# A change to a kernel

A Trainium2 kernel in raw Bass. Each change is traced through the code before it is run; then its result is given, and at the end why.

## The inputs

The reference program's inputs, by name, type and shape:

~~~text
x: float32 [4, 512, 512]
ctx_512: float32 [4, 512, 128]
L0_attn_Wq: float32 [512, 512]
L0_attn_Wk: float32 [512, 512]
L0_attn_Wv: float32 [512, 512]
L0_attn_Wo: float32 [512, 512]
L0_attn_gate: float32 [1, 16, 1, 1]
L0_xattn_Wq: float32 [128, 128]
L0_xattn_Wk: float32 [128, 128]
L0_xattn_gamma_raw: float32 []
L0_ffn_w_cls: float32 [64, 512]
L0_ffn_bias: float32 [64]
L0_ffn_w_gate_up: float32 [32, 512, 512]
L0_ffn_w_down: float32 [32, 256, 512]
L1_attn_w_q: float32 [512, 512]
L1_attn_w_k: float32 [512, 512]
L1_attn_w_v: float32 [512, 512]
L1_attn_w_o: float32 [512, 512]
L1_xattn_Wq: float32 [512, 512]
L1_xattn_Wkv_expand: float32 [1024, 128]
L1_xattn_Wout: float32 [512, 512]
L1_ffn_W1: float32 [2048, 512]
L1_ffn_W2: float32 [512, 2048]
L1_ffn_W3: float32 [2048, 512]
~~~

## The kernel

This version passes the check below. Parts that the changes do not touch are left out, as marked.

~~~python
from contextlib import ExitStack, contextmanager
import concourse.bass as bass
from concourse import mybir
ALU = mybir.AluOpType
ACT = mybir.ActivationFunctionType
AX = mybir.AxisListType
F32 = mybir.dt.float32
F32R = mybir.dt.float32r
BF16 = mybir.dt.bfloat16
I32 = mybir.dt.int32
U32 = mybir.dt.uint32
P = 128
B, S, D = 4, 512, 512
T = B * S
NT = S // P
# ... lines 16 to 26 left out
def semaphores(nc):
    taken = []
    def take(name):
        taken.append(nc.alloc_semaphore(name=name))
        return taken[-1]
    yield take
# ... lines 33 to 41 left out
def constants(nc, env):
    with semaphores(nc) as take, ExitStack() as ctx:
        done = take("const_done")
        copied = take("const_copied")
# ... lines 46 to 51 left out
        def _(pool):
            pool.memset(ident[:], 0.0).then_inc(done, 1)
            pool.memset(scratch[:], 0.0).then_inc(done, 1)
            pool.memset(env.minus_half[:], -0.5).then_inc(done, 1)
# ... lines 56 to 81 left out
def load_weights(nc, env, tag, jobs):
    stages = [(n, r) for n, (w, _, _) in enumerate(jobs) for r in range(w.shape[0] // 512)]
    with semaphores(nc) as take, ExitStack() as ctx:
        sem = lambda n: take(f"{tag}_{n}")
# ... lines 86 to 91 left out
        for s, (n, _) in enumerate(stages):
# ... lines 93 to 111 left out
        @block.scalar
        def _(act):
            for u, (s, c) in enumerate(banks):
                n, r = stages[s]
                act.wait_ge(turned, u + 1)
                act.copy(jobs[n][1][:, c, r * 512:(r + 1) * 512], ps[:, u % 8, :]).then_inc(high_done, 1)
        @block.vector
        def _(dve):
            for u, (s, c) in enumerate(banks):
                n, r = stages[s]
                cols = slice(r * 512, (r + 1) * 512)
                dve.wait_ge(high_done, u + 1)
# ... lines 124 to 133 stand in the diff
    body(B - 1, False)
def attention(nc, env, tag, x_in, x_out, wq, wk, wv, wo, gate=None, ctx_in=None, causal=False):
    linear = gate is not None
    KC = NC if ctx_in is None else 1
    with semaphores(nc) as take, ExitStack() as ctx:
        def sb(name, shape, dtype=F32):
# ... lines 140 to 147 stand in the diff
        load_weights(nc, env, f"{tag}_w", [(wq, *wqT), (wk, *wkT), (wv, *wvT), (wo, *woT)])
        NST = 3
        xs = sb("xs", [P, NT, D])
        res = sb("res", [P, 2, D])
        xnT = pair("xnT", [P, NC, S])
        qT, kT = pair("qT", [P, NC, S]), pair("kT", [P, NC, S])
        v_split = sb("v_split", [P, NT, H, VW], F32R)
        qs, ks = sb("qs", [P, NST, S], F32R), sb("ks", [P, NST, S], F32R)
        probs = sb("probs", [P, NT, S])
        probs_hi, probs_lo = sb("probs_hi", [P, NT, S], F32R), sb("probs_lo", [P, NT, S], F32R)
        heads_out = sb("heads_out", [P, NT, D])
        u_sb = sb("u_sb", [P, 2, S])
# ... lines 160 to 165 left out
        if ctx_in is not None:
# ... lines 167 to 179 left out
        NXT = NC + (ctx_in is not None)
        ONES = 3 if linear else 1
        NS = 6 if linear else 4
        xs_in, ctx_loaded = signal("xs_in", 16), signal("ctx_loaded", 16)
        res_in = [signal(f"res_in{i}", 32) for i in range(2)]
        res_out = [signal(f"res_out{i}", 32) for i in range(2)]
        stat, rstd_done, xn_done = signal("stat", 3 * NT), signal("rstd_done", 1), signal("xn_done", NT)
        xT_ready, xT_hi, xT_lo = signal("xT_ready", NXT), signal("xT_hi", NXT), signal("xT_lo", NXT)
        q_ready, q_hi, q_lo = signal("q_ready", 2 * NC), signal("q_hi", 2 * NC), signal("q_lo", 2 * NC)
        rot_mul, rot_done = signal("rot_mul", 4 * NC), signal("rot_done", 2 * NC)
        v_ready, v_hi, v_lo = signal("v_ready", NT), signal("v_hi", NT), signal("v_lo", NT)
        stack_ready, stack_done = signal("stack_ready", 2 * H), signal("stack_done", 2 * H)
        qk_ready, max_done = signal("qk_ready", H * NT), signal("max_done", H * NT)
        kq_ready, exp_done = signal("kq_ready", H * NT), signal("exp_done", H * NT)
        ph_act, ph_dve = signal("ph_act", H * len(PH_ACT)), signal("ph_dve", H * (NT - len(PH_ACT)))
        pl_dve, pl_pool = signal("pl_dve", H * len(PL_DVE)), signal("pl_pool", H * (NT - len(PL_DVE)))
        pv_step, u_done, uT_ready = signal("pv_step", H * NT), signal("u_done", H), signal("uT_ready", H)
        norm = signal("norm", H * NS)
        oT_ready, oT_hi, oT_lo = signal("oT_ready", NC), signal("oT_hi", NC), signal("oT_lo", NC)
        y_ready, y_done = signal("y_ready", NT), signal("y_done", NT)
        sum_done, clip_done, fexp_done, feat_done = (signal(n, 2 * NC) for n in ("sum_done", "clip_done", "fexp_done", "feat_done"))
        kf_ready, kf_done, v_one_done = signal("kf_ready", NC), signal("kf_done", NC), signal("v_one_done", NC)
        mem_ready, mem_done = signal("mem_ready", NC), signal("mem_done", NC)
        mo_ready, mo_step = signal("mo_ready", 2 * NC), signal("mo_step", 6 * NC)
        const_in, ones_done, gates = sem("const_in"), sem("ones_done"), sem("gates")
        reader, bank_of, before = {}, {}, {}
# ... lines 206 to 211 left out
        stage += [(("cT", 0), xT_lo, NXT)] if ctx_in is not None else []
# ... lines 213 to 240 left out
        def low_done(eng, b, h, t):
            sig, ts = (pl_dve, PL_DVE) if t in PL_DVE else (pl_pool, PL_POOL)
            sig.wait(eng, b, h * len(ts) + ts.index(t) + 1)
        def high_done(eng, b, h, t):
            sig, ts = (ph_act, PH_ACT) if t in PH_ACT else (ph_dve, PH_DVE)
            sig.wait(eng, b, h * len(ts) + ts.index(t) + 1)
# ... lines 247 to 255 left out
        def _(sp):
# ... lines 257 to 260 left out
            x_rows = x_in.rearrange("(b t p) d -> b p t d", p=P, t=NT)
            tile_in = x_in.rearrange("(b t p) d -> t b p d", p=P, t=NT)
            tile_out = x_out.rearrange("(b t p) d -> t b p d", p=P, t=NT)
            def load(b):
                sp.dma_start(xs[:], x_rows[bass.ds(b, 1)].rearrange("b p t d -> (b p) t d")).then_inc(xs_in.sem, 16)
                if ctx_in is not None:
                    sp.dma_start(ctx_sb[:], ctx_in.rearrange("(b t p) d -> b p t d", p=P, t=NT)[bass.ds(b, 1)]
                                 .rearrange("b p t d -> (b p) t d")).then_inc(ctx_loaded.sem, 16)
            def store(b, t):
                y_done.wait(sp, b, t + 1)
                sp.dma_start(tile_out[t, bass.ds(b, 1)].rearrange("b p d -> (b p) d"), res[:, t % 2, :]).then_inc(res_out[t % 2].sem, 16)
            def body(b, more):
                if more:
                    xT_ready.wait(sp, b, NXT)
                    load(b + 1)
                for t in range(NT):
                    res_out[t % 2].wait(sp, b, t // 2 * 16)
                    sp.dma_start(res[:, t % 2, :], tile_in[t, bass.ds(b, 1)].rearrange("b p d -> (b p) d")).then_inc(res_in[t % 2].sem, 16)
                    if t >= 1:
                        store(b, t - 1)
                store(b, NT - 1)
# ... lines 282 to 288 stand in the diff
                prev = before[key] if before[key] is not None else last[bank_of[key]]
                sig, n = reader[prev]
                sig.wait(pe, b, n if before[key] is not None else 0)
            def stack(b, h):
                c, j = h // HC, h % HC
                for which, (hi, lo) in (("qs", qT), ("ks", kT)):
                    take(b, (which, h))
                    pe.matmul(bank((which, h)), select(j, which[0] + "_hi"), hi[:, c, :], start=True, stop=False)
                    pe.matmul(bank((which, h)), select(j, which[0] + "_lo"), lo[:, c, :], start=False, stop=True).then_inc(stack_ready.sem, 1)
            def scores_qk(b, h, t):
                if t == 0:
                    stack_done.wait(pe, b, 2 * h + 2)
                take(b, ("qk", h, t))
# ... lines 302 to 308 left out
            def scores_kq(b, h, t):
                take(b, ("kq", h, t))
# ... lines 311 to 322 left out
            def weigh(b, h, t):
                if t == 0:
                    take(b, ("pv", h))
                low_done(pe, b, h, t)
                lo = keys_from(t)
                for part in (probs_hi, probs_lo):
                    mm = pe.matmul(bank(("pv", h), lo, S, VW - 1), v_split[:, t, h, 0:VW - 1], part[:, t, lo:S],
                                   start=t == 0 and part is probs_hi, stop=t == NT - 1 and part is probs_lo, skip_group_check=True)
                mm.then_inc(pv_step.sem, 1)
            def turn_sums(b, h):
                u_done.wait(pe, b, h + 1)
                take(b, ("uT", h))
# ... lines 335 to 338 left out
            def linear_chunk(b, c):
                feat_done.wait(pe, b, 2 * c + 1)
                take(b, ("kf", c))
# ... lines 342 to 346 left out
                take(b, ("mem", c))
# ... lines 348 to 353 left out
                for half in range(2):
                    take(b, ("mo", c, half))
# ... lines 356 to 360 left out
            def body(b, more):
                for c in range(NC):
                    take(b, ("xT", c))
# ... lines 364 to 368 left out
                if ctx_in is not None:
                    take(b, ("cT", 0))
# ... lines 371 to 375 left out
                for which, c in pairs:
                    from_ctx = which == "k" and ctx_in is not None
# ... lines 378 to 380 left out
                    take(b, (which, c))
# ... lines 382 to 385 left out
                for t in range(NT):
                    take(b, ("v", t))
                    for dc in range(KC):
                        mm = split_mm(pe, bank(("v", t)), [p[:, dc, t * P:(t + 1) * P] for p in (xnT if ctx_in is None else cT)],
# ... lines 390 to 412 left out
                for c in range(NC):
                    take(b, ("oT", c))
# ... lines 415 to 417 left out
                for t in range(NT):
                    take(b, ("y", t))
# ... lines 420 to 487 left out
        def _(dve):
            def layernorm(b):
# ... lines 490 to 500 left out
                for t in range(NT):
                    dve.tensor_scalar(xs[:, t, :], xs[:, t, :], mv[:, t, 0:1], rstd[:, t:t + 1],
                                      ALU.subtract, ALU.mult).then_inc(xn_done.sem, 1)
# ... lines 504 to 519 left out
            def normalise(b, h):
# ... lines 521 to 528 left out
                if linear:
                    step(2, dve.tensor_scalar(rsum[:], rsum[:], g_not[:, h:h + 1], None, ALU.mult))
                by = rsum[:].rearrange("p (t o) -> p t o", o=1).to_broadcast([P, NT, HD])
                dve.tensor_tensor(piece_a[:], uT[:, :, 0:HD], by, ALU.mult).then_inc(norm.sem, 1)
                dve.tensor_tensor(piece_b[:], uT[:, :, HD + 1:2 * HD + 1], by, ALU.mult).then_inc(norm.sem, 1)
# ... lines 534 to 540 left out
            def rotate(b, pair):
# ... lines 542 to 547 left out
                for k, (src, table) in enumerate(((first, cosT), (second, sinT), (second, cosT), (first, sinT))):
                    dve.tensor_tensor(tmp[:, k, :], src, table[:, c, :], ALU.mult).then_inc(rot_mul.sem, 1)
# ... lines 550 to 563 left out
            def linear_out(b, c):
# ... lines 565 to 567 left out
                dve.tensor_tensor(mem[:].rearrange("p h w -> p (h w)"), bank(("mem", c), 0, HW), env.blockmask[:], ALU.mult).then_inc(mem_done.sem, 1)
                for half in range(2):
# ... lines 570 to 575 left out
                    dve.tensor_tensor(den[:], den[:], g_sig[:, HC * c:HC * c + HC].rearrange("p (o h) -> p o h", o=1).to_broadcast([P, 2, HC]),
                                      ALU.mult).then_inc(mo_step.sem, 1)
                    mo_step.wait(dve, b, n + 2)
                    dve.tensor_tensor(heads_out[:, 2 * half:2 * half + 2, c * P:(c + 1) * P].rearrange("p t (h w) -> p t h w", w=HD),
                                      mo[:, :, :, 0:HD], den[:].rearrange("p t (h o) -> p t h o", o=1).to_broadcast([P, 2, HC, HD]),
                                      ALU.mult).then_inc(mo_step.sem, 1)
# ... lines 582 to 620 left out
            dve.tensor_scalar(v_split[:, :, :, HD:HD + 1], env.ident[:, 0:NT * H].rearrange("p (t h o) -> p t h o", h=H, o=1), 0.0, 1.0,
                              ALU.mult, ALU.add).then_inc(ones_done, 1)
            if linear:
# ... lines 624 to 629 left out
                dve.tensor_scalar(g_not[:], g_sig[:], -1.0, 1.0, ALU.mult, ALU.add).then_inc(ones_done, 1)
# ... lines 631 to 634 left out
        def _(pool):
            def rstds(b):
                stat.wait(pool, b, 3 * NT)
                pool.tensor_tensor(rstd[:], mv[:, :, 1], env.minus_half[:, 0:NT], ALU.pow).then_inc(rstd_done.sem, 1)
# ... lines 639 to 671 left out
def alloc_consts(nc, env, ctx):
    def sb(name, shape, dtype=F32):
        return ctx.enter_context(nc.sbuf_tensor(name, shape, dtype))
    env.ident, env.ident_r = sb("ident", [P, P]), sb("ident_r", [P, P], F32R)
    env.sel = sb("sel", [P, HC, 7 * HD], F32R)
    env.causal_qk, env.causal_kq = sb("causal_qk", [P, P], F32R), sb("causal_kq", [P, P], F32R)
    env.blockmask = sb("blockmask", [P, HC * (HD + 1)])
    env.minus_half = sb("minus_half", [P, NT])
E_ROUTED, E_ALL, TOPK = 32, 64, 8
CAP = 256
SLOTS = E_ROUTED * CAP
W_SCALE, W_EPS = 1.5, 1e-20
GRAPH_HEADS = 4
GRAPH_TOP = max(1, int(S * 0.3))
GRAPH_SCALE = 1.0 / ((L // GRAPH_HEADS) ** 0.5 * GRAPH_HEADS)
def graph_and_router(nc, env, tag, x_in, x_out, ctx_in, wq, wk, gamma, w_cls, bias, slot_rows, none_row, slots, weights):
    with semaphores(nc) as take, ExitStack() as ctx:
        def sb(name, shape, dtype=F32):
# ... lines 690 to 697 stand in the diff
        w_raw, wc_raw = sb("w_raw", [P, 2, L]), sb("wc_raw", [E_ALL, D])
        cin = sb("cin", [P, NT, L])
        cT, qT, kT = pair("cT", [P, S]), pair("qT", [P, S]), pair("kT", [P, S])
        sim, work = sb("sim", [P, NT, S]), sb("work", [P, NT, S])
        top = sb("top", [P, NT, 8])
        xs, xo, xn = sb("xs", [P, NT, D]), sb("xo", [P, NT, D]), sb("xn", [P, NT, D])
        stats, mv, rstd = sb("stats", [P, NT, 6]), sb("mv", [P, NT, 2]), sb("rstd", [P, NT])
        carrier = sb("carrier", [P, 1])
        pool_carrier = sb("pool_carrier", [P, 1])
        gam = sb("gam", [P, 4])
        xnT = pair("xnT", [P, NC, S])
        bias_sb = sb("bias", [P, E_ALL])
        iota_i, iota = sb("iota_i", [P, E_ALL], I32), sb("iota", [P, E_ALL])
        before, ones = sb("before", [P, P], BF16), sb("ones", [P, P], BF16)
        tri = sb("tri", [P, P])
        logit, expd, score, biased = (sb(n, [P, NT, E_ALL]) for n in ("logit", "expd", "score", "biased"))
        r4 = sb("r4", [P, 6, NT])
        top_v, top_i = sb("top_v", [P, NT, TOPK]), sb("top_i", [P, NT, TOPK], U32)
        choice = sb("choice", [P, NT * TOPK])
        hot = sb("hot", [P, NT, TOPK, E_ALL])
        prod = sb("prod", [P, NT, TOPK, E_ALL])
        mask = sb("mask", [P, NT, E_ROUTED], BF16)
        place = sb("place", [P, NT, E_ROUTED])
        taken = sb("taken", [P, E_ROUTED])
        k8 = sb("k8", [P, 5, NT * TOPK])
        slot_now = sb("slot_now", [P, NT * TOPK], I32)
# ... lines 724 to 728 left out
            return ap.rearrange("p (n o) -> p n o", o=1).to_broadcast([P, n, width])
        def bcast_mid(ap, n):
            return ap.rearrange("p (o w) -> p o w", o=1).to_broadcast([P, n, ap.shape[-1]])
        MASK, ROUTE_STEPS = 11, 39
        in_sem, xs_in, ctx_sem, out_sem = sem("in"), signal("xs_in", 16), signal("ctx_in", 16), signal("x_out", 16)
        prep_pe, prep_act, prep_dve, prep_pool = sem("prep_pe"), sem("prep_act"), sem("prep_dve"), sem("prep_pool")
        turn, hi, lo = signal("turn", 3), signal("hi", 3), signal("lo", 3)
        xt, xhi, xlo = signal("xt", NC), signal("xhi", NC), signal("xlo", NC)
        sim_ready, sim_copied = signal("sim_ready", NT), signal("sim_copied", NT)
        ROUNDS = (GRAPH_TOP - 1) // 8
        maxed, struck = signal("maxed", NT * (ROUNDS + 1)), signal("struck", NT * ROUNDS)
        tanh_done, kept, adj = signal("tanh_done", NT), signal("kept", NT), signal("adj", NT)
# ... lines 741 to 747 stand in the diff
            sp.wait_ge(prep_pool, 4)
            many = slot_rows.rearrange("(p q r) d -> q p (r d)", p=P, r=zeros.shape[1] // D)
            for q in range(ZERO_DMAS):
                sp.dma_start(many[q], zeros[:]).then_inc(zeroed, 16)
            sp.dma_start(none_row, zeros[0:1, 0:D]).then_inc(zeroed, 16)
            sp.dma_start(w_raw[:, 0, :], wq).then_inc(in_sem, 16)
            sp.dma_start(w_raw[:, 1, :], wk).then_inc(in_sem, 16)
            sp.dma_start(wc_raw[:], w_cls).then_inc(in_sem, 16)
            sp.dma_start(bias_sb[:], bias.partition_broadcast(P)).then_inc(in_sem, 16)
            sp.dma_start(gam[:, 0:1], gamma.partition_broadcast(P)).then_inc(in_sem, 16)
            def load(b):
                sp.dma_start(cin[:], ctx_in.rearrange("(b t p) d -> b p t d", p=P, t=NT)[bass.ds(b, 1)]
                             .rearrange("b p t d -> (b p) t d")).then_inc(ctx_sem.sem, 16)
                sp.dma_start(xs[:], x_in.rearrange("(b t p) d -> b p t d", p=P, t=NT)[bass.ds(b, 1)]
                             .rearrange("b p t d -> (b p) t d")).then_inc(xs_in.sem, 16)
            def body(b, more):
                sums.wait(sp, b, 3 * NT)
                sp.dma_start(x_out.rearrange("(b t p) d -> b p t d", p=P, t=NT)[bass.ds(b, 1)]
                             .rearrange("b p t d -> (b p) t d"), xo[:]).then_inc(out_sem.sem, 16)
                if more:
# ... lines 768 to 774 stand in the diff
            pe.wait_ge(in_sem, 80)
            for n in range(2):
                pe.transpose(ps[:, n, 0:P], w_raw[:, n, :], env.ident[:]).then_inc(prep_pe, 1)
            for c in range(NC):
                mm = pe.transpose(ps[:, 2, c * E_ALL:(c + 1) * E_ALL], wc_raw[:, c * P:(c + 1) * P], env.ident[0:E_ALL, 0:E_ALL])
            mm.then_inc(prep_pe, 1)
            pe.wait_ge(prep_dve, 4)
            def body(b, more):
                ctx_sem.wait(pe, b, 16)
                route.wait(pe, b, 0)
                for t in range(NT):
                    mm = pe.transpose(ps[:, 0, t * P:(t + 1) * P], cin[:, t, :], env.ident[:])
                mm.then_inc(turn.sem, 1)
# ... lines 788 to 822 left out
                mm.then_inc(counted.sem, 1)
# ... lines 824 to 849 left out
        def _(dve):
# ... lines 851 to 865 left out
            dve.tensor_scalar(gam[:, 2:3], gam[:, 1:2], 0.25, None, ALU.mult).then_inc(prep_dve, 1)
            dve.tensor_scalar(gam[:, 3:4], gam[:, 1:2], -1.0, 1.0, ALU.mult, ALU.add).then_inc(prep_dve, 1)
            dve.wait_ge(prep_dve, 10)
            def layernorm(b, src, k):
                for t in range(NT):
                    dve.bn_stats(stats[:, t, :], src[:, t, :]).then_inc(stat.sem, 1)
                stat.wait(dve, b, 3 * NT * k + NT)
                dve.memset(carrier[:], 0.0)
                for t in range(NT):
                    dve.bn_aggr(mv[:, t, :], stats[:, t, :]).then_inc(stat.sem, 1)
                stat.wait(dve, b, 3 * NT * k + 2 * NT)
                for t in range(NT):
                    dve.tensor_scalar(mv[:, t, 1:2], mv[:, t, 1:2], EPS, None, ALU.add).then_inc(stat.sem, 1)
                rstd_done.wait(dve, b, k + 1)
                for t in range(NT):
                    dve.tensor_scalar(xn[:, t, :], src[:, t, :], mv[:, t, 0:1], rstd[:, t:t + 1],
                                      ALU.subtract, ALU.mult).then_inc(xn_done.sem, 1)
            def body(b, more):
                for n, dst in enumerate((cT, qT, kT)):
# ... lines 885 to 891 stand in the diff
                    xn_done.wait(dve, b, t + 1)
                    dve.scalar_tensor_tensor(out=xo[:, t, :], in0=xn[:, t, :], scalar=gam[:, 3:4], in1=xs[:, t, :],
                                             op0=ALU.mult, op1=ALU.add).then_inc(sums.sem, 1)
                sim_copied.wait(dve, b, NT)
                adjT.wait(dve, b, 0)
                dve.memset(carrier[:], 0.0)
                for r in range(ROUNDS + 1):
                    src = sim if r == 0 else work
                    for t in range(NT):
                        dve.max(top[:, t, :], src[:, t, :]).then_inc(maxed.sem, 1)
                    maxed.wait(dve, b, NT * (r + 1))
                    dve.memset(carrier[:], 0.0)
# ... lines 904 to 909 left out
                for t in range(NT):
                    tanh_done.wait(dve, b, t + 1)
                    dve.tensor_scalar(sim[:, t, :], sim[:, t, :], top[:, t, last:last + 1], gam[:, 2:3],
                                      ALU.is_ge, ALU.mult).then_inc(kept.sem, 1)
                for t in range(NT):
                    kept.wait(dve, b, t + 1)
                    dve.scalar_tensor_tensor(out=work[:, t, :], in0=work[:, t, :], scalar=1.0, in1=sim[:, t, :],
                                             op0=ALU.add, op1=ALU.mult).then_inc(adj.sem, 1)
# ... lines 918 to 931 left out
            def router(b):
# ... lines 933 to 945 left out
                step(dve.tensor_tensor(score[:], expd[:], bcast_last(r4[:, 2, :], NT, E_ALL), ALU.mult))
# ... lines 947 to 956 left out
                step(dve.tensor_tensor(hot[:].rearrange("p t k e -> p (t k) e"), bcast_mid(iota[:], NT * TOPK),
                                       bcast_last(choice[:], NT * TOPK, E_ALL), ALU.is_equal))
                with nc.allow_low_precision(reason="zeros and ones"):
                    step(dve.tensor_reduce(mask[:], hot[:, :, :, 0:E_ROUTED].rearrange("p t k e -> p t e k"), AX.X, ALU.add), wait=False)
                assert n[0] == MASK
                for t in range(NT):
                    step(dve.tensor_tensor(prod[:, t], hot[:, t], bcast_mid(score[:, t, :], TOPK), ALU.mult), wait=t == NT - 1)
                step(dve.reduce_sum(k8[:, 0, :], prod[:].rearrange("p t k e -> p (t k) e"), AX.X))
                step(dve.reduce_sum(r4[:, 3, :], k8[:, 0, :].rearrange("p (t k) -> p t k", k=TOPK), AX.X))
                step(dve.tensor_scalar(r4[:, 3, :], r4[:, 3, :], W_EPS, None, ALU.add))
                step(dve.reciprocal(r4[:, 4, :], r4[:, 3, :]))
                step(dve.tensor_scalar(r4[:, 4, :], r4[:, 4, :], W_SCALE, None, ALU.mult))
                step(dve.tensor_tensor(k8[:, 0, :].rearrange("p (t k) -> p t k", k=TOPK), k8[:, 0, :].rearrange("p (t k) -> p t k", k=TOPK),
                                       bcast_last(r4[:, 4, :], NT, TOPK), ALU.mult))
                step(dve.tensor_scalar(k8[:, 1, :], choice[:], float(E_ROUTED), None, ALU.is_lt))
                step(dve.tensor_tensor(k8[:, 2, :], k8[:, 0, :], k8[:, 1, :], ALU.mult))
                step(dve.tensor_tensor(k8[:, 0, :], k8[:, 0, :], k8[:, 2, :], ALU.subtract))
                step(dve.reduce_sum(r4[:, 5, :], k8[:, 0, :].rearrange("p (t k) -> p t k", k=TOPK), AX.X))
                step(dve.tensor_scalar(r4[:, 5, :], r4[:, 5, :], 1.0, None, ALU.add))
                step(dve.tensor_tensor(k8[:, 2, :].rearrange("p (t k) -> p t k", k=TOPK), k8[:, 2, :].rearrange("p (t k) -> p t k", k=TOPK),
                                       bcast_last(r4[:, 5, :], NT, TOPK), ALU.mult))
                counted.wait(dve, b, 1)
                step(dve.tensor_tensor(place[:], ps[:, 3, 0:NT * E_ROUTED].rearrange("p (t e) -> p t e", e=E_ROUTED),
                                       bcast_mid(taken[:], NT), ALU.add))
                step(dve.tensor_tensor(taken[:], taken[:], ps[:, 3, NT * E_ROUTED:(NT + 1) * E_ROUTED], ALU.add))
                for t in range(NT):
                    step(dve.tensor_tensor(prod[:, t, :, 0:E_ROUTED], hot[:, t, :, 0:E_ROUTED], bcast_mid(place[:, t, :], TOPK), ALU.mult),
                         wait=t == NT - 1)
                step(dve.reduce_sum(k8[:, 3, :], prod[:, :, :, 0:E_ROUTED].rearrange("p t k e -> p (t k) e"), AX.X))
                step(dve.tensor_scalar(k8[:, 0, :], k8[:, 3, :], float(CAP), None, ALU.is_lt))
                step(dve.tensor_tensor(k8[:, 1, :], k8[:, 1, :], k8[:, 0, :], ALU.mult))
                step(dve.scalar_tensor_tensor(out=k8[:, 4, :], in0=choice[:], scalar=float(CAP), in1=k8[:, 3, :], op0=ALU.mult, op1=ALU.add))
# ... lines 989 to 995 stand in the diff
                assert n[0] == ROUTE_STEPS, n[0]
            batches(dve, body)
        @block.gpsimd
        def _(pool):
            pool.memset(tri[:], 1.0).then_inc(prep_pool, 1)
            pool.memset(ones[:], 1.0)
            pool.memset(pool_carrier[:], 0.0)
            pool.wait_ge(prep_pool, 1)
            pool.affine_select(out=tri[:], in_=tri[:], compare_op=ALU.is_gt, fill=0.0, base=0,
                               pattern=[[1, P]], channel_multiplier=-1).then_inc(prep_pool, 1)
            pool.iota(iota_i[:], pattern=[[1, E_ALL]], base=0, channel_multiplier=0).then_inc(prep_pool, 1)
            pool.memset(zeros[:], 0.0).then_inc(prep_pool, 1)
            def body(b, more):
                for k in range(2):
                    stat.wait(pool, b, 3 * NT * (k + 1))
                    pool.tensor_tensor(rstd[:], mv[:, :, 1], env.minus_half[:, 0:NT], ALU.pow).then_inc(rstd_done.sem, 1)
                slots_done.wait(pool, b, 1)
                pool.tensor_tensor(pool_carrier[:], pool_carrier[:], pool_carrier[:], ALU.mult)
                for t in range(NT):
                    for k in range(TOPK):
# ... lines 1016 to 1024 stand in the diff
    G = I_DIM // P
    CT = CAP // P
    PAIRS = E_ROUTED // 2
    with semaphores(nc) as take, ExitStack() as ctx:
# ... lines 1029 to 1035 stand in the diff
        rows = sb("rows", [P, 2, CT, D])
        x_hi, x_lo = sb("x_hi", [P, 2, NC, CAP], F32R), sb("x_lo", [P, 2, NC, CAP], F32R)
        silu, hid = sb("silu", [P, 2, G * CAP]), sb("hid", [P, 2, G * CAP])
        h_hi, h_lo = sb("h_hi", [P, 2, G, CAP], F32R), sb("h_lo", [P, 2, G, CAP], F32R)
        y = sb("y", [P, 2, CT, D])
        ps = ctx.enter_context(nc.psum_tensor(f"{tag}_ps", [P, 8, 512], F32))
        w_in, rows_in, y_out = signals("w_in", 32), signals("rows_in", 16), signals("y_out", 16)
        gu_hi_done, gu_lo_done = signals("gu_hi_done", 1), signals("gu_lo_done", 1)
        d_hi_done, d_lo_done = signals("d_hi_done", 1), signals("d_lo_done", 1)
        turned, x_hi_done, x_lo_done = signals("turned", 1), signals("x_hi_done", 1), signals("x_lo_done", 1)
        gu_ready, silu_done, hid_done = signals("gu_ready", 1), signals("silu_done", 1), signals("hid_done", 1)
        h_hi_done, h_lo_done = signals("h_hi_done", 1), signals("h_lo_done", 1)
        y_ready, y_act, y_dve = signals("y_ready", CT), signals("y_act", 1), signals("y_dve", 1)
        def pairs(eng, body):
            with eng.Fori(0, PAIRS - 1) as i:
                body(i, 0, True)
                body(i, 1, True)
            body(PAIRS - 1, 0, False)
            body(PAIRS - 1, 1, False)
# ... lines 1055 to 1060 left out
        def _(sp):
            def load(i, u):
                e = i * 2 + u
                gu_lo_done[u].wait(sp, i, 0)
                d_lo_done[u].wait(sp, i, 0)
                sp.dma_start(raw_gu[:, u], gu_dram[bass.ds(e, 1)].rearrange("e p c f -> (e p) c f")).then_inc(w_in[u].sem, 16)
                sp.dma_start(raw_d[:, u], d_dram[bass.ds(e, 1)].rearrange("e p c f -> (e p) c f")).then_inc(w_in[u].sem, 16)
                turned[u].wait(sp, i, 0)
                sp.dma_start(rows[:, u], rows_dram[bass.ds(e, 1)].rearrange("e p t d -> (e p) t d")).then_inc(rows_in[u].sem, 16)
            def body(i, u, more):
                if more:
                    load(i + 1, u)
                y_act[u].wait(sp, i, 1)
                y_dve[u].wait(sp, i, 1)
                sp.dma_start(y_dram[bass.ds(i * 2 + u, 1)].rearrange("e p t d -> (e p) t d"), y[:, u]).then_inc(y_out[u].sem, 16)
            load(0, 0)
# ... lines 1077 to 1083 stand in the diff
                rows_in[u].wait(pe, i, 16)
                if after is not None:
                    x_lo_done[after[1]].wait(pe, after[0], 1)
                for c in range(NC):
                    for t in range(CT):
                        at = c * CAP + t * P
                        mm = pe.transpose(ps[:, at // 512, at % 512:at % 512 + P], rows[:, u, t, c * P:(c + 1) * P], env.ident[:])
                mm.then_inc(turned[u].sem, 1)
            def gate_up(i, u):
                gu_hi_done[u].wait(pe, i, 1)
                gu_lo_done[u].wait(pe, i, 1)
                x_lo_done[u].wait(pe, i, 1)
                hid_done[u].wait(pe, i, 0)
# ... lines 1097 to 1103 left out
            def down(i, u, after):
# ... lines 1105 to 1107 left out
                if after is not None:
# ... lines 1109 to 1118 left out
            with pe.Fori(0, PAIRS - 1) as i:
# ... lines 1120 to 1125 left out
            gate_up(PAIRS - 1, 1)
            down(PAIRS - 1, 0, ((PAIRS - 1, 0), 1))
            down(PAIRS - 1, 1, ((PAIRS - 1, 1), 0))
# ... lines 1129 to 1131 left out
        def _(act):
# ... lines 1133 to 1141 left out
            def body(i, u, more):
# ... lines 1143 to 1149 left out
                y_out[u].wait(act, i, 0)
# ... lines 1151 to 1158 left out
        def _(dve):
# ... lines 1160 to 1167 left out
            def body(i, u, more):
                silu_done[u].wait(dve, i, 1)
                dve.tensor_tensor(hid[:, u, :], silu[:, u, :], ps[:, 3 + 2 * u, :], ALU.mult).then_inc(hid_done[u].sem, 1)
# ... lines 1171 to 1175 left out
                y_out[u].wait(dve, i, 0)
# ... lines 1177 to 1184 left out
        def _(pool):
            def split_d(i, u):
                d_hi_done[u].wait(pool, i, 1)
                pool.tensor_tensor(flat(d_lo[:, u]), flat(raw_d[:, u]), flat(d_hi[:, u]).bitcast(F32), ALU.subtract
                                   ).then_inc(d_lo_done[u].sem, 1)
            def body(i, u, more):
                if more:
                    split_d(i + 1, u)
            split_d(0, 0)
            split_d(0, 1)
            pairs(pool, body)
def combine(nc, env, tag, x_in, x_out, out_rows, slots, weights):
# ... lines 1197 to 1209 stand in the diff
        rows_in = x_in.rearrange("(t p) d -> t p d", p=P)
        rows_out = x_out.rearrange("(t p) d -> t p d", p=P)
        @block.sync
        def _(sp):
            with sp.Fori(0, HALF) as i:
                for u in range(2):
                    out_sem[u].wait(sp, i, 0)
                    sp.dma_start(acc[:, u, :], rows_in[bass.ds(i * 2 + u, 1)].rearrange("t p d -> (t p) d")).then_inc(x_sem[u].sem, 16)
                for u in range(2):
# ... lines 1219 to 1225 stand in the diff
                for u in range(2):
                    at = (i * 2 + u) * TOPK
                    summed[u].wait(pool, i, 0)
                    pool.tensor_tensor(pool_carrier[:, 2 * u + 0:2 * u + 1], env.minus_half[:, 0:1], env.minus_half[:, 0:1], ALU.mult)
                    pool.tensor_copy(slot_now[:, u, :], slots[:, bass.ds(at, TOPK)]).then_inc(slot_sem[u].sem, 1)
                    slot_sem[u].wait(pool, i, 1)
                    pool.tensor_tensor(pool_carrier[:, 2 * u + 1:2 * u + 2], env.minus_half[:, 0:1], env.minus_half[:, 0:1], ALU.mult)
                    for k in range(TOPK):
                        pool.indirect_dma_start(got[:, u, k, :], None, out_rows, bass.IndirectOffsetOnAxis(slot_now[:, u, k:k + 1], 0)
                                                ).then_inc(got_sem[u].sem, 16)
        @block.vector
        def _(dve):
            with dve.Fori(0, HALF) as i:
                for u in range(2):
                    at = (i * 2 + u) * TOPK
                    summed[u].wait(dve, i, 0)
                    dve.memset(carrier[:], 0.0)
                    dve.tensor_copy(weight_now[:, u, :], weights[:, bass.ds(at, TOPK)]).then_inc(weight_sem[u].sem, 1)
                    weight_sem[u].wait(dve, i, 1)
                    x_sem[u].wait(dve, i, 16)
                    got_sem[u].wait(dve, i, 16 * TOPK)
                    for k in range(TOPK):
                        if k:
                            summed[u].wait(dve, i, k)
                        dve.scalar_tensor_tensor(out=acc[:, u, :], in0=got[:, u, k, :], scalar=weight_now[:, u, k:k + 1], in1=acc[:, u, :],
                                                 op0=ALU.mult, op1=ALU.add).then_inc(summed[u].sem, 1)
HID = 2048
def network(nc, env, tag, x_in, x_mid, x_out, w1, w3, w2):
    HC2 = HID // P
    HALF = HC2 // 2
    with ExitStack() as ctx:
        def sb(name, shape, dtype=F32, stack=ctx):
            return stack.enter_context(nc.sbuf_tensor(f"{tag}_{name}", shape, dtype))
        w2m = sb("w2m", [P, NT, HID])
        had = sb("had", [P, P], F32R)
        with semaphores(nc) as take, ExitStack() as prep:
            other = sb("w2n", [P, NT, HID], stack=prep)
            had_raw = sb("had_raw", [P, P], stack=prep)
            w2_in, mixed = (take(f"{tag}_{n}") for n in ("w2_in", "mixed"))
# ... lines 1265 to 1270 left out
            def _(dve):
# ... lines 1272 to 1281 left out
                assert src is w2m
# ... lines 1283 to 1286 left out
        w1T, w3T, w2T = pair("w1", [P, NC, HALF * P]), pair("w3", [P, NC, HALF * P]), pair("w2", [P, HALF, D])
        for half in range(2):
            rows = slice(half * HALF * P, (half + 1) * HALF * P)
            load_weights(nc, env, f"{tag}_w{half}", [(w1[rows, :], *w1T), (w3[rows, :], *w3T)])
            with semaphores(nc) as take, ExitStack() as prep:
# ... lines 1292 to 1294 left out
                turned, t_hi_done, t_lo_done, prod, sc_done, w_hi, w_lo = (
                    take(f"{tag}_{n}{half}") for n in ("turned", "thi", "tlo", "prod", "sc", "whi", "wlo"))
                block = prep.enter_context(nc.Block())
                @block.tensor
                def _(pe):
# ... lines 1300 to 1305 left out
                    for k in range(HALF):
                        at = (half * HALF + k) * P
# ... lines 1308 to 1314 left out
                    product(HALF - 1)
                @block.scalar
                def _(act):
# ... lines 1318 to 1324 left out
                    for k in range(HALF):
# ... lines 1326 to 1331 left out
                    second(HALF - 1)
                @block.vector
                def _(dve):
                    def second(k):
                        dve.wait_ge(w_hi, k + 1)
                        dve.tensor_tensor(w2T[1][:, k, :], scaled[:, k % 2, :], w2T[0][:, k, :].bitcast(F32), ALU.subtract).then_inc(w_lo, 1)
                    for k in range(HALF):
                        dve.wait_ge(t_hi_done, k + 1)
                        dve.tensor_tensor(t_lo[:, k % 2, :], ps[:, k % 2, :], t_hi[:, k % 2, :].bitcast(F32), ALU.subtract).then_inc(t_lo_done, 1)
                        if k >= 1:
                            second(k - 1)
                    second(HALF - 1)
            half_network(nc, env, f"{tag}{half}", x_in, (x_in, x_mid)[half], (x_mid, x_out)[half], w1T, w3T, w2T, HALF)
def half_network(nc, env, tag, x_in, x_res, x_out, w1T, w3T, w2T, chunks):
    with semaphores(nc) as take, ExitStack() as ctx:
        def sb(name, shape, dtype=F32):
# ... lines 1348 to 1355 stand in the diff
        xnT = pair("xnT", [P, NC, S])
        stats, mv, rstd, carrier = sb("stats", [P, NT, 6]), sb("mv", [P, NT, 2]), sb("rstd", [P, NT]), sb("carrier", [P, 1])
        gated, hid = sb("gated", [P, 2, S]), sb("hid", [P, 2, S])
        h_hi, h_lo = sb("h_hi", [P, 2, S], F32R), sb("h_lo", [P, 2, S], F32R)
        ps = ctx.enter_context(nc.psum_tensor(f"{tag}_ps", [P, 8, 512], F32))
        xs_in, res_in, out_sem = signal("xs_in", 16), signal("res_in", 16), signal("out", 16)
        stat, rstd_done, xn_done = signal("stat", 3 * NT), signal("rstd_done", 1), signal("xn_done", NT)
        xT_ready, xT_hi, xT_lo = signal("xT_ready", NC), signal("xT_hi", NC), signal("xT_lo", NC)
        gu_ready, silu_done, hid_done = signal("gu_ready", chunks), signal("silu_done", chunks), signal("hid_done", chunks)
        h_hi_done, h_lo_done, used = signal("h_hi_done", chunks), signal("h_lo_done", chunks), signal("used", chunks)
        y_done = signal("y_done", NT)
        block = ctx.enter_context(nc.Block())
        @block.sync
        def _(sp):
            def batch(x, b):
                return x.rearrange("(b t p) d -> b p t d", p=P, t=NT)[bass.ds(b, 1)].rearrange("b p t d -> (b p) t d")
            def body(b, more):
                out_sem.wait(sp, b, 0)
                sp.dma_start(res[:], batch(x_res, b)).then_inc(res_in.sem, 16)
                if more:
                    xT_ready.wait(sp, b, NC)
                    sp.dma_start(xs[:], batch(x_in, b + 1)).then_inc(xs_in.sem, 16)
                y_done.wait(sp, b, NT)
# ... lines 1379 to 1385 stand in the diff
                if k >= 2:
                    hid_done.wait(pe, b, k - 1)
                for n, w in enumerate((w1T, w3T)):
                    for c in range(NC):
                        mm = split_mm(pe, ps[:, 2 * (k % 2) + n, :], [p[:, c, k * P:(k + 1) * P] for p in w],
                                      [p[:, c, :] for p in xnT], c == 0, c == NC - 1)
                mm.then_inc(gu_ready.sem, 1)
            def down(b, k):
                h_lo_done.wait(pe, b, k + 1)
                if k == 0:
                    y_done.wait(pe, b, 0)
                for t in range(NT):
                    mm = split_mm(pe, ps[:, 4 + t, :], [h[:, k % 2, t * P:(t + 1) * P] for h in (h_hi, h_lo)],
# ... lines 1399 to 1430 left out
        def _(dve):
            def layernorm(b):
# ... lines 1433 to 1443 left out
                for t in range(NT):
                    dve.tensor_scalar(xs[:, t, :], xs[:, t, :], mv[:, t, 0:1], rstd[:, t:t + 1],
                                      ALU.subtract, ALU.mult).then_inc(xn_done.sem, 1)
            def body(b, more):
# ... lines 1448 to 1450 left out
                for k in range(chunks):
                    silu_done.wait(dve, b, k + 1)
                    dve.tensor_tensor(hid[:, k % 2, :], gated[:, k % 2, :], ps[:, 2 * (k % 2) + 1, :], ALU.mult).then_inc(hid_done.sem, 1)
# ... lines 1454 to 1464 left out
        def _(pool):
            def rstds(b):
                stat.wait(pool, b, 3 * NT)
                pool.tensor_tensor(rstd[:], mv[:, :, 1], env.minus_half[:, 0:NT], ALU.pow).then_inc(rstd_done.sem, 1)
            rstds(0)
            with pool.Fori(0, B - 1) as b:
                rstds(b + 1)
def decoder(nc, arg, out):
    env = Env()
    env.cos, env.sin, env.hadamard = arg["cos"], arg["sin"], arg["hadamard"]
# ... lines 1475 to 1480 left out
    with ExitStack() as ctx:
# ... lines 1482 to 1485 left out
        with ExitStack() as moe:
            slots = moe.enter_context(nc.sbuf_tensor("slots", [P, B * NT * TOPK], I32))
            weights = moe.enter_context(nc.sbuf_tensor("weights", [P, B * NT * TOPK], F32))
# ... lines 1489 to 1508 left out
def kernel(**inputs):
# ... lines 1510 to 1521 left out
    out = nc.dram_tensor("out_0_dram", (B, S, D), F32, kind="ExternalOutput").ap()
# ... lines 1523 to 1525 left out
~~~

## The check

Each version is built for the chip and then run in the instruction-level simulator with its race detector on. The run must end, and the outputs must be finite and agree with the reference within bounds. A version can fail by a data race, a semaphore race, a deadlock, NaN or inf, wrong values, a read of memory that it has not written, or a refusal by the build. The simulator fills memory that was never written with NaN and refuses most reads of bytes that still belong to an earlier tile. The race detector takes semaphore waits and drains, with what follows from them, as order. Queue order serves between TensorE's matmuls and transposes, except in the row-tile case below; on another engine it does not order a compute instruction's write after an earlier compute instruction's read, whatever the distance. It also counts as data races, when nothing orders them, two engines on one PSUM bank and 32-partition quadrant, reads included; two matmuls from different row tiles of one tiling mode into one bank and quadrant; and two Pool instructions in which different Q7 cores both read or both write the same 16 partitions, the cores being counted from each operand's start partition. A wait on an engine's compute instruction covers its earlier compute instructions. Most reads of SBUF or PSUM bytes last written under another tensor's name are refused, padding included.

## Change 1, to the kernel above

~~~diff
--- before.py
+++ after.py
@@ -124,10 +124,13 @@
                 dve.tensor_tensor(jobs[n][2][:, c, cols], ps[:, u % 8, :],
                                   jobs[n][1][:, c, cols].bitcast(F32), ALU.subtract).then_inc(low_done, 1)
 class Signal:
-    def __init__(self, sem, per):
-        self.sem, self.per = sem, per
+    def __init__(self, nc, sem, per, start=1):
+        self.sem, self.per, self.start = sem, per, start
+        if start:
+            nc.sync.sem_inc(sem, start)
     def wait(self, eng, b, n):
-        eng.wait_ge(self.sem, b * self.per + n)
+        assert self.start or n > 0 or b is B
+        eng.wait_ge(self.sem, b * self.per + n + self.start)
 def batches(eng, body):
     with eng.Fori(0, B - 1) as b:
         body(b, True)
@@ -140,8 +143,8 @@
             return ctx.enter_context(nc.sbuf_tensor(f"{tag}_{name}", shape, dtype))
         def sem(name):
             return take(f"{tag}_{name}")
-        def signal(name, per):
-            return Signal(sem(name), per)
+        def signal(name, per, start=1):
+            return Signal(nc, sem(name), per, start)
         def pair(name, shape):
             return sb(f"{name}_hi", shape, F32R), sb(f"{name}_lo", shape, F32R)
         wqT, wkT, wvT, woT = pair("wq", [P, NC, D]), pair("wk", [P, KC, D]), pair("wv", [P, KC, D]), pair("wo", [P, NC, D])
@@ -282,7 +285,7 @@
             load(0)
             batches(sp, body)
             for i in range(2):
-                sp.wait_ge(res_out[i].sem, 32 * B)
+                res_out[i].wait(sp, B, 0)
         @block.tensor
         def _(pe):
             def take(b, key):
@@ -690,8 +693,8 @@
             return ctx.enter_context(nc.sbuf_tensor(f"{tag}_{name}", shape, dtype))
         def sem(name):
             return take(f"{tag}_{name}")
-        def signal(name, per):
-            return Signal(sem(name), per)
+        def signal(name, per, start=1):
+            return Signal(nc, sem(name), per, start)
         def pair(name, shape):
             return sb(f"{name}_hi", shape, F32R), sb(f"{name}_lo", shape, F32R)
         wqT, wkT, wcT = pair("wq", [P, L]), pair("wk", [P, L]), pair("wc", [P, NC, E_ALL])
@@ -741,7 +744,8 @@
         adjT, sums = signal("adjT", NT), signal("sums", 3 * NT)
         stat, rstd_done, xn_done = signal("stat", 6 * NT), signal("rstd_done", 2), signal("xn_done", 2 * NT)
         logits_ready, exp_done, route = signal("logits_ready", 1), signal("exp_done", 1), signal("route", ROUTE_STEPS)
-        counted, slots_done, scattered = signal("counted", 1), signal("slots_done", 1), signal("scattered", NT * TOPK * 16)
+        counted, slots_done, scattered = signal("counted", 1), signal("slots_done", 1), signal("scattered", NT * TOPK * 16, start=0)
+        stored = signal("stored", 1)
         block = ctx.enter_context(nc.Block())
         @block.sync
         def _(sp):
@@ -768,7 +772,7 @@
                     load(b + 1)
             load(0)
             batches(sp, body)
-            sp.wait_ge(out_sem.sem, 16 * B)
+            out_sem.wait(sp, B, 0)
             sp.wait_ge(zeroed, 16 * (ZERO_DMAS + 1))
         @block.tensor
         def _(pe):
@@ -885,7 +889,7 @@
                     hi.wait(dve, b, n + 1)
                     dve.tensor_tensor(dst[1][:], ps[:, n, :], dst[0][:].bitcast(F32), ALU.subtract).then_inc(lo.sem, 1)
                 xs_in.wait(dve, b, 16)
-                scattered.wait(dve, b, 0)
+                stored.wait(dve, b, 0)
                 out_sem.wait(dve, b, 0)
                 layernorm(b, xs, 0)
                 for t in range(NT):
@@ -989,7 +993,7 @@
                 step(dve.scalar_tensor_tensor(out=k8[:, 4, :], in0=k8[:, 4, :], scalar=-float(SLOTS), in1=k8[:, 1, :], op0=ALU.add, op1=ALU.mult))
                 step(dve.tensor_scalar(k8[:, 4, :], k8[:, 4, :], float(SLOTS), None, ALU.add))
                 at = b * (NT * TOPK)
-                scattered.wait(dve, b, 0)
+                stored.wait(dve, b, 0)
                 dve.tensor_tensor(weights[:, bass.ds(at, NT * TOPK)], k8[:, 2, :], k8[:, 1, :], ALU.mult)
                 dve.tensor_copy(slots[:, bass.ds(at, NT * TOPK)], k8[:, 4, :])
                 dve.tensor_copy(slot_now[:], k8[:, 4, :]).then_inc(slots_done.sem, 1)
@@ -1016,9 +1020,11 @@
                         n = t * TOPK + k
                         pool.indirect_dma_start(slot_rows, bass.IndirectOffsetOnAxis(slot_now[:, n:n + 1], 0), xn[:, t, :], None,
                                                 bounds_check=SLOTS - 1, oob_is_err=False).then_inc(scattered.sem, 16)
+                scattered.wait(pool, b, NT * TOPK * 16)
+                pool.tensor_tensor(pool_carrier[:], pool_carrier[:], pool_carrier[:], ALU.mult).then_inc(stored.sem, 1)
             pool.wait_ge(zeroed, 16 * (ZERO_DMAS + 1))
             batches(pool, body)
-            pool.wait_ge(scattered.sem, NT * TOPK * 16 * B)
+            stored.wait(pool, B, 0)
 I_DIM = 256
 def experts(nc, env, tag, slot_rows, out_rows, w_gate_up, w_down):
     F = 2 * I_DIM // P
@@ -1029,7 +1035,7 @@
         def sb(name, shape, dtype=F32):
             return ctx.enter_context(nc.sbuf_tensor(f"{tag}_{name}", shape, dtype))
         def signals(name, per):
-            return [Signal(take(f"{tag}_{name}{u}"), per) for u in range(2)]
+            return [Signal(nc, take(f"{tag}_{name}{u}"), per) for u in range(2)]
         raw_gu, raw_d = sb("raw_gu", [P, 2, NC, 2 * I_DIM]), sb("raw_d", [P, 2, G, D])
         gu_hi, gu_lo = sb("gu_hi", [P, 2, NC, 2 * I_DIM], F32R), sb("gu_lo", [P, 2, NC, 2 * I_DIM], F32R)
         d_hi, d_lo = sb("d_hi", [P, 2, G, D], F32R), sb("d_lo", [P, 2, G, D], F32R)
@@ -1077,7 +1083,7 @@
             load(0, 1)
             pairs(sp, body)
             for u in range(2):
-                sp.wait_ge(y_out[u].sem, 16 * PAIRS)
+                y_out[u].wait(sp, PAIRS, 0)
         @block.tensor
         def _(pe):
             def turn(i, u, after):
@@ -1197,13 +1203,13 @@
     with semaphores(nc) as take, ExitStack() as ctx:
         def sb(name, shape, dtype=F32):
             return ctx.enter_context(nc.sbuf_tensor(f"{tag}_{name}", shape, dtype))
-        def signals(name, per):
-            return [Signal(take(f"{tag}_{name}{u}"), per) for u in range(2)]
+        def signals(name, per, start=1):
+            return [Signal(nc, take(f"{tag}_{name}{u}"), per, start) for u in range(2)]
         got = sb("got", [P, 2, TOPK, D])
         acc = sb("acc", [P, 2, D])
         slot_now, weight_now = sb("slot_now", [P, 2, TOPK], I32), sb("weight_now", [P, 2, TOPK])
         carrier, pool_carrier = sb("carrier", [P, 1]), sb("pool_carrier", [P, 4])
-        x_sem, got_sem, out_sem = signals("x_in", 16), signals("got", 16 * TOPK), signals("out", 16)
+        x_sem, got_sem, out_sem = signals("x_in", 16), signals("got", 16 * TOPK, start=0), signals("out", 16)
         slot_sem, weight_sem, summed = signals("slot", 1), signals("weight", 1), signals("summed", TOPK)
         HALF = B * NT // 2
         block = ctx.enter_context(nc.Block())
@@ -1219,7 +1225,7 @@
                     summed[u].wait(sp, i, TOPK)
                     sp.dma_start(rows_out[bass.ds(i * 2 + u, 1)].rearrange("t p d -> (t p) d"), acc[:, u, :]).then_inc(out_sem[u].sem, 16)
             for u in range(2):
-                sp.wait_ge(out_sem[u].sem, 16 * HALF)
+                out_sem[u].wait(sp, HALF, 0)
         @block.gpsimd
         def _(pool):
             with pool.Fori(0, HALF) as i:
@@ -1348,8 +1354,8 @@
             return ctx.enter_context(nc.sbuf_tensor(f"{tag}_{name}", shape, dtype))
         def sem(name):
             return take(f"{tag}_{name}")
-        def signal(name, per):
-            return Signal(sem(name), per)
+        def signal(name, per, start=1):
+            return Signal(nc, sem(name), per, start)
         def pair(name, shape):
             return sb(f"{name}_hi", shape, F32R), sb(f"{name}_lo", shape, F32R)
         xs, res = sb("xs", [P, NT, D]), sb("res", [P, NT, D])
@@ -1379,7 +1385,7 @@
                 sp.dma_start(batch(x_out, b), res[:]).then_inc(out_sem.sem, 16)
             sp.dma_start(xs[:], batch(x_in, 0)).then_inc(xs_in.sem, 16)
             batches(sp, body)
-            sp.wait_ge(out_sem.sem, 16 * B)
+            out_sem.wait(sp, B, 0)
         @block.tensor
         def _(pe):
             def gate_up(b, k):
~~~

### Trace

1. The diff, hunk by hunk.
- `Signal`: takes `nc` and `start=1`, issues `nc.sync.sem_inc(sem, start)` at construction, adds `start` to every wait, and asserts `self.start or n > 0 or b is B`.
- `attention.signal`: passes `start` on; all its signals start at 1.
- Final store wait on `res_out[i]`: `wait(sp, B, 0)`.
- `graph_and_router.signal`: as in attention.
- `scattered` gets `start=0`; new signal `stored`, 1 per batch, start 1.
- Final `out_sem` wait goes through `Signal.wait`.
- The first DVE wait on `scattered` (before `layernorm` rewrites `xn`) moves to `stored`.
- The second one (before `slot_now` is rewritten) moves to `stored`.
- Pool: waits for `scattered`, then a `pool_carrier` product increments `stored`; the final wait moves to `stored`.
- `experts.signals`: start 1 for all.
- Final `y_out[u]` wait: `wait(sp, PAIRS, 0)`.
- `combine.signals`: `got_sem` start 0, the others start 1.
- Final `out_sem[u]` wait: `wait(sp, HALF, 0)`.
- `half_network.signal`: start 1.
- Its final `out_sem` wait: `wait(sp, B, 0)`.

2. Can the new assert fire? Only `scattered` and `got_sem` have start 0. The printed waits are `scattered.wait(pool, b, NT * TOPK * 16)` with n = 4·8·16 = 512 and `got_sem[u].wait(dve, i, 16 * TOPK)` with n = 128. Both are positive, and the two waits with n = 0 on `scattered` are gone.

3. Do the final waits ask for the right totals? `res_out[i]`: 4·32 + 0 + 1 = 129; each batch stores two tiles per slot at 16 each, 128 in all, plus the start. `out_sem` in the router and in `half_network`: 4·16 + 1 = 65. `y_out[u]`: `PAIRS` = 16, 16·16 + 1 = 257. `combine`: `HALF` = 8, 8·16 + 1 = 129. `stored`: 4·1 + 1 = 5. Each is the old total plus one, reachable once the start increment and all stores have landed. Waits on `.sem` that bypass `Signal.wait` could stand in the omitted lines; none is printed.

4. Does `stored` cover what `scattered` covered? The scatters read `xn[:, t, :]` and `slot_now[:, n:n + 1]`. Batch 0: Pool issues 32 DMAs, waits for 512, then raises `stored` from 1 to 2. DVE in batch 0 waits for 1, in batch 1 for 2, in batch 2 for 3, in batch 3 for 4. Pool's waits are 512, 1024, 1536, 2048. Pool issues no scatter of batch b+1 before its wait of batch b, so each count is made of finished batches only. The rewrite of `xn` in batch b+1 thus follows the scatters of batch b, provided the count 2 is the start plus Pool's first increment. No cycle arises: DVE in batch b+1 needs Pool to finish batch b, which needs from DVE only `stat` and `slots_done` of batch b.

5. The added Pool instruction and its neighbours. It reads and writes `pool_carrier`, a [128, 1] SBUF tensor first written by `pool.memset(pool_carrier[:], 0.0)`, so engine and memory are legal and the bytes are written under that name. Both carry the same start partition, so each Q7 core keeps its 16 partitions. The earlier product, after `slots_done.wait(pool, b, 1)`, has no increment, and no wait names it. Between it and the new product stand 32 indirect DMAs and the wait for their completion. Those DMAs are issued from the Pool queue after the earlier product, but the check lets a wait cover earlier instructions only for an engine's instruction, and it does not say whether a DMA completion covers the issuer's earlier compute. This pair is an open candidate for a data race at the end of batch 0. The next pair is ordered: new product of batch b, `stored`, DVE's wait, `slots_done` of batch b+1, Pool's wait, next carrier product.

6. Is a starting value of 1 allowed on a DMA semaphore? The Trainium skill, "DMA: Bandwidth & Descriptors", says a DMA semaphore must be 0 at its first DMA use and be waited on in multiples of 16. The change keeps 0 for `scattered` and `got_sem`, the two fed from the Pool queue. It starts `xs_in`, `ctx_loaded`, `ctx_in`, `res_in`, `res_out`, `x_out`, `w_in`, `rows_in`, `y_out`, `x_in` and `out` at 1, all fed from SP. `xs_in.wait` in batch 0 now asks 17, and `res_out[t % 2].wait(sp, b, t // 2 * 16)` asks 1, 1, 17, 17 for t = 0..3 in batch 0 and 97, 97, 113, 113 in batch 3. These break the rule as worded. The page does not say that the build enforces it for SP-issued DMAs. In value, 17 still needs all 16 parts plus the start, since the start is counted once.

7. Is the start increment ordered before the engines' increments? It is issued on SP outside any block. In `attention` the signals are created after `load_weights(...)`, whose block has ended by then, and before the attention block. No printed line makes PE, ACT, DVE or Pool wait for SP's increments before the block starts. Whether `nc.Block()` or the omitted end of `semaphores` does so is not printed, and the Trainium skill does not say. The order must therefore be traced through data.

8. Through data, attention, batch 0. SP runs the increments, then `load(0)`. DVE's layernorm depends on `xs_in` at 17, which includes SP's increment on that semaphore and a DMA issued after every `sem_inc` in SP's stream. `stat`, `rstd_done`, `xn_done` and all later signals are raised downstream of it. The waits with n = 0, such as `sig.wait(pe, b, ... else 0)` in `take`, ask 1 in batch 0, and the producer's first increment lies downstream of that same wait or, for `("pv", 1)`, of the wait for the same 1 made earlier for `("pv", 0)`. So only the start can meet them first. In batch 1 they ask `per` + 1, which is the start plus all of batch 0.

9. The other phases. Router: PE starts from `in_sem` at 80 and `ctx_sem` at 17, both from SP DMAs; `stored` is first raised by Pool after `slots_done`, downstream of DVE's wait for 1. Experts: `load(0, 0)` waits for 1 on `gu_lo_done`, `d_lo_done` and `turned` on SP itself, before the DMAs that feed their producers. `half_network` follows the attention pattern. `combine`: Pool passes `summed[u]` at 1, copies `slots`, raises `slot_sem[u]` and waits for 2. SP creates `slot0` and `slot1` before `summed0` and `summed1`, so the start of `slot_sem` is issued before the increment that releases Pool; the same holds for `weight_sem` and DVE. Even reversed, the count 2 needs both increments. At i = 3 the waits are `summed` 25, `slot_sem` 5, `got_sem` 512; at i = 7, 57, 9 and 1024, with `out_sem` ending at 129.

10. Does a leftover count harm the next phase? Every semaphore ends one higher than before. Semaphores are handed back in the lines after `yield take`, which are left out. A clear there followed by a new `sem_inc` on a reused semaphore would need an order that the printed lines neither give nor deny.

11. Weighing. All counts shift by exactly one on both sides, the assert holds, and the `stored` chain closes without a cycle. No fault is certain on the printed lines. Possible ones, in the order met: a refusal over nonzero starts on SP-fed DMA semaphores, a semaphore race between a start increment and a clear or wait at a phase boundary, and the carrier pair of step 5. The riskiest new access is the added `pool_carrier` product; the only line that can close it is `scattered.wait(pool, b, NT * TOPK * 16)`. The rewrites of `xn` and `slot_now` are closed by `stored.wait(dve, b, 0)`. A pass is forecast, with modest confidence.

Verdict before the run: it passes the check (chance of passing: 57 in 100).

### Result

The version failed with a data race.

~~~text
RaceCondition: Single-core race (core 0)
READ(gr_pool_carrier) without proper synchronization with prior op WRITE(gr_pool_carrier) which is Pool instruction #302, but this READ is only synchronized with Pool instructions through #301.
Prior Instruction I-8709 :  PL TensorTensor wait:S[gr_slots_done]>=R[Pool_tmp_8706] out=[dt.float32@gr_pool_carrier_set:[[1, 128], [1, 1]]] in=[dt.float32@gr_pool_carrier_set:[[1, 128], [1, 1]], dt.float32@gr_pool_carrier_set:[[1, 128], [1, 1]]] op=AluOpType.mult 
Current Instruction I-8811 :  PL TensorTensor wait:S[gr_scattered]>=R[Pool_tmp_8808] out=[dt.float32@gr_pool_carrier_set:[[1, 128], [1, 1]]] in=[dt.float32@gr_pool_carrier_set:[[1, 128], [1, 1]], dt.float32@gr_pool_carrier_set:[[1, 128], [1, 1]]] op=AluOpType.mult  update:S[gr_stored]++1
~~~

## Trying a fix

Step 5 found this pair: I-8811, added before `stored`, reads `pool_carrier` written by Pool #302, I-8709, while covered only through #301. A repair needs separate bytes per product, as `combine` has; waiting on I-8709 would need another semaphore.

~~~diff
--- before.py
+++ after.py
@@ -707,5 +707,5 @@
         stats, mv, rstd = sb("stats", [P, NT, 6]), sb("mv", [P, NT, 2]), sb("rstd", [P, NT])
         carrier = sb("carrier", [P, 1])
-        pool_carrier = sb("pool_carrier", [P, 1])
+        pool_carrier = sb("pool_carrier", [P, 2])
         gam = sb("gam", [P, 4])
         xnT = pair("xnT", [P, NC, S])
@@ -1015,5 +1015,5 @@
                     pool.tensor_tensor(rstd[:], mv[:, :, 1], env.minus_half[:, 0:NT], ALU.pow).then_inc(rstd_done.sem, 1)
                 slots_done.wait(pool, b, 1)
-                pool.tensor_tensor(pool_carrier[:], pool_carrier[:], pool_carrier[:], ALU.mult)
+                pool.tensor_tensor(pool_carrier[:, 0:1], pool_carrier[:, 0:1], pool_carrier[:, 0:1], ALU.mult)
                 for t in range(NT):
                     for k in range(TOPK):
@@ -1022,5 +1022,5 @@
                                                 bounds_check=SLOTS - 1, oob_is_err=False).then_inc(scattered.sem, 16)
                 scattered.wait(pool, b, NT * TOPK * 16)
-                pool.tensor_tensor(pool_carrier[:], pool_carrier[:], pool_carrier[:], ALU.mult).then_inc(stored.sem, 1)
+                pool.tensor_tensor(pool_carrier[:, 1:2], pool_carrier[:, 1:2], pool_carrier[:, 1:2], ALU.mult).then_inc(stored.sem, 1)
             pool.wait_ge(zeroed, 16 * (ZERO_DMAS + 1))
             batches(pool, body)
~~~

The two products share no byte, so neither a read nor a write needs order between them. The existing memset fills both columns. Across batches each column is ordered by `stored`, DVE's wait and `slots_done`. The tensor grows by four bytes per partition and no count changes. The remaining risk is a fault hidden behind this one, in the later `experts`, `combine` or network phases, whose start increments have not yet been reached. Chance of passing: 80 in 100.

The patched version passed the check.

The run confirms separate columns and found no later fault; it was not run on a chip. This removes the conflict without added order and keeps the change. No value that the program computes changes, so in effect the patch only quiets the check. The try's "A repair needs separate bytes per product" and "waiting on I-8709 would need another semaphore" are false: `stored` at 2 per batch could count both products, with a wait for the first. `combine` already uses separate columns, so no printed place needs the same mend.

## Why change 1 failed

The check's rule decides: a wait on an engine's compute instruction covers its earlier compute instructions, and `scattered` is raised by DMAs alone, whose issue nothing orders after the earlier product.

In the passing kernel the product stood once per batch. Pool's next `rstd_done` increment, waited on by DVE ahead of `slots_done`, covered it.

Only the checker objects: the carrier holds 0.0 from the memset, 0·0 stays 0, and no printed line but the two products reads it.

The trace in hindsight. Step 5 found the pair and called it "an open candidate for a data race at the end of batch 0". Step 11 went wrong: it wrote "the only line that can close it is `scattered.wait(pool, b, NT * TOPK * 16)`" and forecast a pass, assuming without support that a DMA completion orders the issuing engine's earlier compute. Its "No fault is certain on the printed lines" is false too, since the printed products and the check's rule decide the pair. No Pool compute instruction lies between the two products, so the gap recurs in every batch and should have ranked first.

The counts of steps 3, 4, 6 and 9 recount correctly, but three summaries overreach. `scattered` and `got_sem` start at 0 and plain semaphores such as `in_sem` are unchanged, so step 10's "Every semaphore ends one higher than before" and step 11's "All counts shift by exactly one on both sides" are false. `stored` is new, so step 3's "Each is the old total plus one" does not hold for its 5. The nonzero starts feared in steps 6, 7 and 10 remain in the patched version, which passed; that settles the build and the simulator only, and step 6's skill rule still stands for the chip.

To carry over. When a change adds an instruction on an engine other than TensorE that touches bytes an earlier compute instruction of that engine wrote, look for a drain between them, or for a wait, direct or through other engines, on an increment from that earlier instruction or a later compute instruction of the same engine. For the race detector, a wait on the completion of DMAs that were merely issued in between does not cover it; their issue must itself be ordered after the earlier instruction.
